# A change to a kernel

A Trainium2 kernel in Tile for eight cores. Each change is traced through the code before it is run; then its result is given, and at the end why.

## The inputs

From the reference program:

~~~python
kernel_name = 'mk_seq_preln_d2_jaxref_r8_c6674a'
~~~

The reference program's inputs, by name, type and shape, before any split over the cores:

~~~text
L0_attn_x: bfloat16 [32, 256, 128]
L0_attn_Wkqv: bfloat16 [16, 128, 264]
L0_attn_bkqv: bfloat16 [16, 264]
L0_attn_Wp: bfloat16 [128, 128]
L0_attn_bp: bfloat16 [128]
L0_ffn_gate_w: bfloat16 [16, 128]
L0_ffn_e_bias: bfloat16 [16]
L0_ffn_gate_proj: bfloat16 [16, 64, 128]
L0_ffn_up_proj: bfloat16 [16, 64, 128]
L0_ffn_down_proj: bfloat16 [16, 128, 64]
L0_ffn_shared_gate_w: bfloat16 [64, 128]
L0_ffn_shared_up_w: bfloat16 [64, 128]
L0_ffn_shared_down_w: bfloat16 [128, 64]
L1_attn_wq: bfloat16 [128, 128]
L1_attn_wk: bfloat16 [128, 128]
L1_attn_wv: bfloat16 [128, 128]
L1_attn_wo: bfloat16 [128, 128]
L1_ffn_w1: bfloat16 [128, 512]
L1_ffn_b1: bfloat16 [512]
L1_ffn_w2: bfloat16 [512, 128]
L1_ffn_b2: bfloat16 [128]
~~~

## The kernel

This version passes the check below.

~~~python
import math
from concourse import mybir
import concourse.bass as bass
dt = mybir.dt
A = mybir.AluOpType
AF = mybir.ActivationFunctionType
AX = mybir.AxisListType
BF = dt.bfloat16
F32 = dt.float32
NB = 4
NT = 2
H = 16
def input_shard_spec():
    return {"L0_attn_x": (("core_a", "core_b", "hbm"), None, None)}
def kernel(tc, ins, outs):
    nc = tc.nc
    V, S, G, T = nc.vector, nc.scalar, nc.gpsimd, nc.tensor
    out = outs[0]
    from contextlib import ExitStack
    with ExitStack() as es:
        es.enter_context(nc.allow_low_precision(reason="bf16 operands"))
        wp = es.enter_context(tc.sbuf_pool(name="w", bufs=1))
        sb = es.enter_context(tc.sbuf_pool(name="sb", bufs=2))
        ps = es.enter_context(tc.psum_pool(name="ps", bufs=1))
        def big(name="big"):
            return ps.tile([128, 1024], F32, name=name, tag="big", bufs=2)
        def qs(name="qs", dtype=F32):
            return ps.tile([128, 512 if dtype == F32 else 1024], dtype, name=name, tag="qs", bufs=2)
        def sm(name="sm", dtype=F32):
            return ps.tile([128, 512 if dtype == F32 else 1024], dtype, name=name, tag="sm", bufs=1)
        def acc(name="acc"):
            return ps.tile([128, 512], F32, name=name, tag="acc", bufs=1)
        nc.scalar.preload_act_table_set("exp_and_others")
        x0 = wp.tile([128, NB, NT, 128], BF, name="x0")
        xin = ins["L0_attn_x"].rearrange("b (t p) d -> p b t d", p=128)
        wkqv = sb.tile([128, H, 264], BF, name="wkqv", tag="hp", bufs=2)
        wsrc = ins["L0_attn_Wkqv"].rearrange("h d e -> d h e")
        nc.sync.dma_start(out=x0[:, 0:2], in_=xin[:, 0:2])
        nc.sync.dma_start(out=wkqv[:, 0:4], in_=wsrc[:, 0:4])
        bq = wp.tile([16, 264], BF, name="bq")
        nc.sync.dma_start(out=bq[:], in_=ins["L0_attn_bkqv"][:, :])
        nc.sync.dma_start(out=wkqv[:, 4:8], in_=wsrc[:, 4:8])
        nc.sync.dma_start(out=x0[:, 2:4], in_=xin[:, 2:4])
        nc.sync.dma_start(out=wkqv[:, 8:12], in_=wsrc[:, 8:12])
        nc.sync.dma_start(out=wkqv[:, 12:16], in_=wsrc[:, 12:16])
        bvr = wp.tile([1, 144], BF, name="bvr")
        G.memset(bvr[:], 0.0)
        nc.sync.dma_start(out=bvr[:, 0:128].rearrange("p (h e) -> p h e", e=8),
                          in_=ins["L0_attn_bkqv"][:, 256:264].unsqueeze(0))
        wpj = wp.tile([128, 128], BF, name="wpj")
        nc.sync.dma_start(out=wpj[:], in_=ins["L0_attn_Wp"][:, :])
        bpr = wp.tile([1, 128], BF, name="bpr")
        nc.sync.dma_start(out=bpr[:], in_=ins["L0_attn_bp"][:].unsqueeze(0))
        gwn = wp.tile([16, 128], BF, name="gwn")
        nc.sync.dma_start(out=gwn[:], in_=ins["L0_ffn_gate_w"][:, :])
        b1n = wp.tile([4, 128], BF, name="b1n")
        nc.sync.dma_start(out=b1n[:], in_=ins["L1_ffn_b1"].rearrange("(c p) -> c p", p=128))
        ebr = wp.tile([128, 16], BF, name="ebr")
        nc.sync.dma_start(out=ebr[:], in_=ins["L0_ffn_e_bias"][:].unsqueeze(0).to_broadcast([128, 16]))
        gpn = sb.tile([128, 8, 128], BF, name="gpn", tag="z2", bufs=3)
        nc.sync.dma_start(out=gpn[:], in_=ins["L0_ffn_gate_proj"].rearrange("(a e) i h -> (e i) a h", e=2))
        upn = sb.tile([128, 8, 128], BF, name="upn", tag="z2", bufs=3)
        nc.sync.dma_start(out=upn[:], in_=ins["L0_ffn_up_proj"].rearrange("(a e) i h -> (e i) a h", e=2))
        dpn = sb.tile([128, 16, 64], BF, name="dpn", tag="z2", bufs=3)
        nc.sync.dma_start(out=dpn[:], in_=ins["L0_ffn_down_proj"].rearrange("e h i -> h e i"))
        sgu = wp.tile([128, 128], BF, name="sgu")
        nc.sync.dma_start(out=sgu[0:64], in_=ins["L0_ffn_shared_gate_w"][:, :])
        nc.sync.dma_start(out=sgu[64:128], in_=ins["L0_ffn_shared_up_w"][:, :])
        sdn = wp.tile([128, 64], BF, name="sdn")
        nc.sync.dma_start(out=sdn[:], in_=ins["L0_ffn_shared_down_w"][:, :])
        wl1 = wp.tile([128, 4, 128], BF, name="wl1")
        for i, n in enumerate(("wq", "wk", "wv", "wo")):
            nc.sync.dma_start(out=wl1[:, i], in_=ins["L1_attn_" + n][:, :])
        w1 = wp.tile([128, 512], BF, name="w1")
        nc.sync.dma_start(out=w1[:], in_=ins["L1_ffn_w1"][:, :])
        w2 = wp.tile([128, 4, 128], BF, name="w2")
        nc.sync.dma_start(out=w2[:], in_=ins["L1_ffn_w2"].rearrange("(c p) d -> p c d", p=128))
        b2r = wp.tile([1, 128], BF, name="b2r")
        nc.sync.dma_start(out=b2r[:], in_=ins["L1_ffn_b2"][:].unsqueeze(0))
        ident = wp.tile([128, 128], BF, name="ident")
        G.memset(ident[:], 1.0)
        G.affine_select(ident[:], ident[:], pattern=[[1, 128]], compare_op=A.is_equal, fill=0.0,
                        base=0, channel_multiplier=-1)
        ones = wp.tile([1, 256], BF, name="ones")
        G.memset(ones[:], 1.0)
        mhalf = wp.tile([128, 2], F32, name="mhalf")
        G.memset(mhalf[:], -0.5)
        epsb = wp.tile([128, 1], F32, name="epsb")
        V.memset(epsb[:], 1e-5)
        warm = wp.tile([128, 512], BF, name="warm")
        V.memset(warm[:], 0.0)
        pwarm = big("pwarm")
        for i in range(9):
            T.matmul(pwarm[:, 0:512], lhsT=warm[:, 0:128], rhs=warm[:])
        lastact = [None]
        fence = {}
        def act_last(i):
            lastact[0] = i
        def after(f, kind):
            if kind not in fence:
                fence[kind] = lastact[0]
            if fence[kind] is None:
                return f()
            with tc.issue_after(fence[kind].ins):
                return f()
        def ln_stats(xt, b0, nb):
            st = sb.tile([128, nb, NT, 6], F32, name="st", bufs=4)
            mv = sb.tile([128, nb, NT, 2], F32, name="mv", bufs=4)
            for b in range(nb):
                for t in range(NT):
                    V.bn_stats(st[:, b, t], xt[:, b0 + b, t])
            for b in range(nb):
                for t in range(NT):
                    V.bn_aggr(mv[:, b, t], st[:, b, t])
            return mv
        def rstd_pool(mv):
            rs = sb.tile([128, NT], F32, name="rs", bufs=4)
            G.tensor_scalar(rs[:], mv[:, 0, :, 1], 1e-5, None, A.add)
            G.tensor_tensor(rs[:], rs[:], mhalf[:], A.pow)
            return rs
        def ln_apply(xt, b, mv, rs, xT, neng, ceng, pt):
            xh = sb.tile([128, NT, 128], BF, name="xh", bufs=3)
            if neng == "act":
                nb_ = sb.tile([128, NT], F32, name="nb_", bufs=3)
                V.scalar_tensor_tensor(nb_[:], mv[:, :, 0], -1.0, rs, A.mult, A.mult)
            for t in range(NT):
                if neng == "act":
                    S.activation(xh[:, t], xt[:, b, t], AF.Identity, bias=nb_[:, t:t + 1], scale=rs[:, t:t + 1])
                else:
                    neng.tensor_scalar(xh[:, t], xt[:, b, t], mv[:, t, 0:1], rs[:, t:t + 1], A.subtract, A.mult)
            for t in range(NT):
                T.transpose(pt[:, 128 * t:128 * t + 128], xh[:, t], ident[:])
            (S.copy if ceng == "act" else V.tensor_copy)(xT[:, 256 * b:256 * b + 256], pt[:, 0:256])
        def layernorm_T(xt, b, xT, neng=None, ceng="dve"):
            mv = ln_stats(xt, b, 1)
            rs = rstd_pool(mv)
            ln_apply(xt, b, mv[:, 0], rs[:], xT, neng or V, ceng, sm("pt", BF))
        x1T = wp.tile([128, 1024], BF, name="x1T")
        for b0 in (0, 2):
            mv = ln_stats(x0, b0, 2)
            rs = sb.tile([128, 2, NT], F32, name="rs0")
            G.tensor_scalar(rs[:], mv[:, :, :, 1], 1e-5, None, A.add)
            powi = G.tensor_tensor(rs[:], rs[:], mhalf[:].unsqueeze(2).to_broadcast([128, 2, NT]), A.pow)
            for b in (b0, b0 + 1):
                ln_apply(x0, b, mv[:, b - b0], rs[:, b - b0], x1T, V, "act", qs("pt0", BF))
        mh = wp.tile([128, H, 128], BF, name="mh")
        qb = wp.tile([128, H], F32, name="qb")
        bqT = wp.tile([128, H], BF, name="bqT")
        pbq = qs("pbq", BF)
        T.transpose(pbq[:, 0:16], bq[:, 128:256], ident[0:16, 0:16])
        V.tensor_copy(bqT[:], pbq[:, 0:16])
        wT = sb.tile([128, H, 2, 128], BF, name="wT", tag="hp", bufs=2)
        def prep_m(g):
            pw = big("pw")
            pwb = pw[:].bitcast(BF)
            for j in range(4):
                for s in range(2):
                    o = (j * 2 + s) * 128
                    T.transpose(pwb[:, o:o + 128], wkqv[:, 4 * g + j, 128 * s:128 * s + 128], ident[:])
            wTg = wT[:, 4 * g:4 * g + 4].rearrange("p a s d -> p (a s d)")
            V.tensor_copy(wTg, pwb[:, 0:1024])
            pm = big("pm")
            for j in range(4):
                h = 4 * g + j
                T.matmul(pm[:, 128 * j:128 * j + 128], lhsT=wT[:, h, 1], rhs=wT[:, h, 0])
            for j in range(4):
                h = 4 * g + j
                T.matmul(pm[:, 512 + j:513 + j], lhsT=wT[:, h, 0], rhs=bqT[:, h:h + 1])
            S.copy(mh[:, 4 * g:4 * g + 4].rearrange("p a d -> p (a d)"), pm[:, 0:512])
            V.tensor_copy(qb[:, 4 * g:4 * g + 4], pm[:, 512:516])
        wv0 = wp.tile([128, 144], BF, name="wv0")
        def prep_v():
            V.tensor_copy(wv0[:, 0:128].rearrange("p (h e) -> p h e", e=8), wkqv[:, :, 256:264])
            V.tensor_copy(wv0[:, 128:144], qb[:])
        ebl = wp.tile([128, NB, NT, H], F32, name="ebl")
        rsum = wp.tile([128, NB * NT], F32, name="rsum")
        va = wp.tile([128, NB, NT, H, 9], BF, name="va")
        lrec = wp.tile([128, NB, NT, H], F32, name="lrec")
        x1 = wp.tile([128, NB, NT, 128], F32, name="x1")
        x2T = wp.tile([128, 1024], BF, name="x2T")
        scale = 1.0 / math.sqrt(128.0)
        def l0_v(b, safe=False):
            pv = qs("pv")
            p3 = pv[:, 0:288].rearrange("p (t c) -> p t c", t=NT)
            for t in range(NT):
                tok = slice(256 * b + 128 * t, 256 * b + 128 * t + 128)
                T.matmul(p3[:, t], lhsT=x1T[:, tok], rhs=wv0[:], start=True, stop=False)
                T.matmul(p3[:, t], lhsT=ones[:, 0:128], rhs=bvr[:], start=False, stop=True)
            pvv = p3[:, :, 0:128].rearrange("p t (h e) -> p t h e", e=8)
            if safe:
                V.tensor_copy(va[:, b, :, :, 0:8], pvv)
                G.memset(va[:, b, :, :, 8:9], 1.0)
            else:
                S.activation(ebl[:, b], p3[:, :, 128:144], AF.Exp, scale=scale)
                V.tensor_tensor(va[:, b, :, :, 0:8], pvv, ebl[:, b].unsqueeze(3).to_broadcast([128, NT, H, 8]), A.mult)
                G.tensor_copy(va[:, b, :, :, 8:9], ebl[:, b].unsqueeze(3))
        qTs = {}
        def l0_q(b, g, safe=False):
            if g == 0:
                qTs[b] = sb.tile([128, H, 256], BF, name="qT", tag="qT", bufs=2)
            qT = qTs[b]
            for k in range(2):
                h0 = 4 * g + 2 * k
                pq = qs("pq")
                for j in range(2):
                    T.matmul(pq[:, 256 * j:256 * j + 256], lhsT=mh[:, h0 + j], rhs=x1T[:, 256 * b:256 * b + 256])
                if safe:
                    V.tensor_tensor(qT[:, h0:h0 + 2], pq[:].rearrange("p (j n) -> p j n", j=2),
                                    qb[:, h0:h0 + 2].unsqueeze(2).to_broadcast([128, 2, 256]), A.add)
                else:
                    (S.copy if g % 2 == 1 and k == 1 else V.tensor_copy)(qT[:, h0:h0 + 2].rearrange("p j n -> p (j n)"), pq[:])
        def l0_attention(b):
            qT = qTs[b]
            p0 = sb.tile([128, H, 256], BF, name="p0", tag="hp", bufs=2)
            p1 = sb.tile([128, H, 128], BF, name="p1", tag="zc", bufs=2)
            po = acc("po")
            def av(hs):
                for h in hs:
                    T.matmul(po[:, 9 * h:9 * h + 9], lhsT=p0[:, h, 0:128], rhs=va[:, b, 0, h], start=(h == 0), stop=False)
                    o = 144 + 9 * h
                    T.matmul(po[:, o:o + 9], lhsT=p0[:, h, 128:256], rhs=va[:, b, 0, h], start=False, stop=False)
                    T.matmul(po[:, o:o + 9], lhsT=p1[:, h], rhs=va[:, b, 1, h], start=False, stop=(h == H - 1))
            for g in range(4):
                pS = big("pS")
                for k in range(2):
                    h0 = 4 * g + 2 * k
                    T.matmul(pS[:, 512 * k:512 * k + 512], lhsT=x1T[:, 256 * b:256 * b + 128], rhs=qT[:, h0:h0 + 2, :])
                act_last(S.activation(p0[:, 4 * g:4 * g + 4].rearrange("p a n -> p (a n)"), pS[:], AF.Exp, scale=scale))
                G.affine_select(p0[:, 4 * g:4 * g + 4, 0:128], p0[:, 4 * g:4 * g + 4, 0:128],
                                pattern=[[0, 4], [1, 128]], compare_op=A.is_ge, fill=0.0, base=0, channel_multiplier=-1)
                if g % 2 == 1:
                    h0 = 4 * (g - 1)
                    pS = big("pS1")
                    for k in range(2):
                        T.matmul(pS[:, 512 * k:512 * k + 512], lhsT=x1T[:, 256 * b + 128:256 * b + 256],
                                 rhs=qT[:, h0 + 4 * k:h0 + 4 * k + 4, 128:256])
                    act_last(S.activation(p1[:, h0:h0 + 8].rearrange("p a n -> p (a n)"), pS[:], AF.Exp, scale=scale))
                    G.affine_select(p1[:, h0:h0 + 8], p1[:, h0:h0 + 8],
                                    pattern=[[0, 8], [1, 128]], compare_op=A.is_ge, fill=0.0, base=0, channel_multiplier=-1)
                if b + 1 < NB:
                    if g == 0:
                        l0_v(b + 1)
                    l0_q(b + 1, g)
                if g == 2:
                    av(range(0, 8))
            av(range(8, 16))
            l0_finish(b, po)
        def l0_finish(b, po):
            po4 = po[:, 0:288].rearrange("p (a e) -> p a e", e=9)
            lr = lrec[:, b].rearrange("p t h -> p (t h)")
            V.reciprocal(lr, po4[:, :, 8])
            sa = sb.tile([128, NT, 128], BF, name="sa")
            V.tensor_tensor(sa[:].rearrange("p t (h e) -> p (t h) e", e=8), po4[:, :, 0:8],
                            lr.unsqueeze(2).to_broadcast([128, 32, 8]), A.mult)
            proj_residual(sa, b, wpj, bpr, x0, x1)
            layernorm_T(x1, b, x2T, V)
        def proj_residual(sa, b, w, brow, xi, xo):
            pt = sm("ptp", BF)
            for t in range(NT):
                T.transpose(pt[:, 128 * t:128 * t + 128], sa[:, t], ident[:])
            saT = sb.tile([128, 256], BF, name="saT")
            V.tensor_copy(saT[:], pt[:, 0:256])
            pp = sm("pp")
            for t in range(NT):
                o = pp[:, 128 * t:128 * t + 128]
                T.matmul(o, lhsT=saT[:, 128 * t:128 * t + 128], rhs=w, start=True, stop=brow is None)
                if brow is not None:
                    T.matmul(o, lhsT=ones[:, 0:128], rhs=brow[:], start=False, stop=True)
            V.tensor_tensor(xo[:, b].rearrange("p t d -> p (t d)"), xi[:, b].rearrange("p t d -> p (t d)"), pp[:, 0:256], A.add)
        tri4 = wp.tile([128, 4, 4], F32, name="tri4")
        V.memset(tri4[:], 0.0)
        for g in range(1, 4):
            V.memset(tri4[:, g, 0:g], 1.0)
        zfill = wp.tile([128, 16], F32, name="zfill")
        for e in range(16):
            V.memset(zfill[:, e:e + 1], -1e-30 * (e + 1))
        selp = wp.tile([16, 8, 2, 64], BF, name="selp")
        with tc.issue_after(powi.ins):
            G.memset(selp[:], 1.0)
        G.affine_select(selp[:].rearrange("p a j i -> p (a j) i"), selp[:].rearrange("p a j i -> p (a j) i"),
                        pattern=[[1, 16], [0, 64]], compare_op=A.is_equal, fill=0.0, base=0, channel_multiplier=-1)
        bdm = wp.tile([128, 4, 9], F32, name="bdm")
        V.memset(bdm[:], 0.0)
        for j in range(4):
            V.memset(bdm[32 * j:32 * j + 32, j, :], 1.0)
        wTt = wp.tile([16, 1024], BF, name="wTt")
        gwT = wp.tile([128, 16], BF, name="gwT")
        def router(c, safe=False):
            NT = 4
            pl = sm("pl")
            for t in range(NT):
                T.matmul(pl[:, 16 * t:16 * t + 16], lhsT=x2T[:, 512 * c + 128 * t:512 * c + 128 * t + 128], rhs=gwT[:])
            sc = sb.tile([128, NT, 16], F32, name="sc")
            f = lambda a: a[:].rearrange("p t e -> p (t e)")
            if safe:
                S.activation(f(sc), pl[:, 0:64], AF.Exp, scale=-1.0)
                V.tensor_scalar(f(sc), f(sc), 1.0, None, A.add)
                V.reciprocal(f(sc), f(sc))
            else:
                S.activation(f(sc), pl[:, 0:64], AF.Tanh, scale=0.5)
                V.tensor_scalar(f(sc), f(sc), 0.5, 0.5, A.mult, A.add)
            ch = sb.tile([128, NT, 16], F32, name="ch")
            V.tensor_tensor(ch[:], sc[:], ebr[:].unsqueeze(1).to_broadcast([128, NT, 16]), A.add)
            c4 = ch[:].rearrange("p t (g j k) -> p (t g) j k", j=2, k=2)
            hi = sb.tile([128, 16, 2], F32, name="hi")
            lo = sb.tile([128, 16, 2], F32, name="lo")
            V.tensor_tensor(hi[:], c4[:, :, :, 0], c4[:, :, :, 1], A.max)
            V.tensor_tensor(lo[:], c4[:, :, :, 0], c4[:, :, :, 1], A.min)
            t1 = sb.tile([128, 3, 16], F32, name="t1")
            V.tensor_tensor(t1[:, 0], hi[:, :, 0], hi[:, :, 1], A.max)
            V.tensor_tensor(t1[:, 1], hi[:, :, 0], hi[:, :, 1], A.min)
            V.tensor_tensor(t1[:, 2], lo[:, :, 0], lo[:, :, 1], A.max)
            V.tensor_tensor(t1[:, 1], t1[:, 1], t1[:, 2], A.max)
            gs = sb.tile([128, NT, 4], F32, name="gs")
            V.tensor_tensor(gs[:].rearrange("p t g -> p (t g)"), t1[:, 0], t1[:, 1], A.add)
            cm = sb.tile([128, NT, 4, 4], F32, name="cm")
            ce = sb.tile([128, NT, 4, 4], F32, name="ce")
            mine = gs[:].unsqueeze(3).to_broadcast([128, NT, 4, 4])
            other = gs[:].unsqueeze(2).to_broadcast([128, NT, 4, 4])
            V.tensor_tensor(cm[:], other, mine, A.is_gt)
            V.tensor_tensor(ce[:], other, mine, A.is_equal)
            V.tensor_tensor(ce[:], ce[:], tri4[:].unsqueeze(1).to_broadcast([128, NT, 4, 4]), A.mult)
            V.tensor_tensor(cm[:], cm[:], ce[:], A.add)
            rk = sb.tile([128, NT, 4], F32, name="rk")
            V.tensor_reduce(rk[:].rearrange("p t g -> p (t g)"), cm[:].rearrange("p t g k -> p (t g) k"), AX.X, A.add)
            gm = sb.tile([128, NT, 4], dt.uint32, name="gm")
            V.tensor_scalar(gm[:], rk[:], 2.0, None, A.is_lt)
            tp = sb.tile([128, NT, 16], F32, name="tp")
            V.tensor_copy(tp[:], zfill[:].unsqueeze(1).to_broadcast([128, NT, 16]))
            gmf = sb.tile([128, NT, 16], dt.uint32, name="gmf")
            V.tensor_copy(gmf[:].rearrange("p t (g k) -> p (t g) k", k=4),
                          gm[:].rearrange("p t g -> p (t g)").unsqueeze(2).to_broadcast([128, 16, 4]))
            V.copy_predicated(f(tp), f(gmf), f(ch))
            m8 = sb.tile([128, NT, 8], F32, name="m8")
            rp = sb.tile([128, NT, 16], F32, name="rp")
            for t in range(NT):
                V.max(m8[:, t], tp[:, t])
            V.tensor_copy(m8[:, :, 4:8], m8[:, :, 0:1].to_broadcast([128, NT, 4]))
            wr = sb.tile([128, NT, 16], F32, name="wr")
            for t in range(NT):
                q8 = sb.tile([128, 16], F32, name="q8", bufs=4)
                V.match_replace(out=q8[:], in_to_replace=m8[:, t], in_values=tp[:, t], imm_value=1e30)
                V.tensor_scalar(rp[:, t], q8[:], 1e29, None, A.is_ge)
            V.tensor_tensor(f(wr), f(sc), f(rp), A.mult)
            sm_ = sb.tile([128, NT], F32, name="sm_")
            V.tensor_reduce(rsum[:, 4 * c:4 * c + 4], wr[:], AX.X, A.add)
            V.tensor_scalar(sm_[:], rsum[:, 4 * c:4 * c + 4], 1e-20, None, A.add)
            V.reciprocal(sm_[:], sm_[:])
            V.tensor_scalar(sm_[:], sm_[:], 2.5, None, A.mult)
            wb = sb.tile([128, NT, 16], BF, name="wb")
            V.tensor_tensor(wb[:], wr[:], sm_[:].unsqueeze(2).to_broadcast([128, NT, 16]), A.mult)
            yield
            pt = sm("ptw", BF)
            for t in range(NT):
                T.transpose(pt[0:16, 128 * t:128 * t + 128], wb[:, t], ident[:])
            S.copy(wTt[:, 512 * c:512 * c + 512], pt[0:16, 0:512])
        guT = wp.tile([128, 2, 8, 128], BF, name="guT")
        sguT = wp.tile([128, 128], BF, name="sguT")
        dT = wp.tile([128, 8, 128], BF, name="dT")
        sdT = wp.tile([64, 128], BF, name="sdT")
        wl1T = wp.tile([128, 4, 128], BF, name="wl1T")
        b1T = wp.tile([128, 4], F32, name="b1T")
        def prep_router():
            pt = sm("ptg", BF)
            T.transpose(pt[:, 0:16], gwn[:], ident[0:16, 0:16])
            T.transpose(pt[:, 16:20], b1n[:], ident[0:4, 0:4])
            V.tensor_copy(gwT[:], pt[:, 0:16])
            V.tensor_copy(b1T[:], pt[:, 16:20])
        def prep_moe():
            for s, src in ((0, gpn), (1, upn)):
                pt = qs("ptm", BF)
                for a in range(8):
                    T.transpose(pt[:, 128 * a:128 * a + 128], src[:, a], ident[:])
                V.tensor_copy(guT[:, s].rearrange("p a d -> p (a d)"), pt[:])
            pt = qs("ptm", BF)
            for a in range(8):
                T.transpose(pt[:, 128 * a:128 * a + 128], dpn[:, 2 * a:2 * a + 2].rearrange("p e i -> p (e i)"), ident[:])
            V.tensor_copy(dT[:].rearrange("p a d -> p (a d)"), pt[:])
            pt = qs("ptm", BF)
            T.transpose(pt[:, 0:128], sgu[:], ident[:])
            T.transpose(pt[0:64, 128:256], sdn[:], ident[:])
            for i in range(4):
                T.transpose(pt[:, 256 + 128 * i:384 + 128 * i], wl1[:, i], ident[:])
            V.tensor_copy(sguT[:], pt[:, 0:128])
            V.tensor_copy(sdT[:], pt[0:64, 128:256])
            V.tensor_copy(wl1T[:].rearrange("p a d -> p (a d)"), pt[:, 256:768])
        x2 = wp.tile([128, NB, NT, 128], F32, name="x2")
        x3T = wp.tile([128, 1024], BF, name="x3T")
        def moe(c, filler=None, mid=None):
            tok = slice(512 * c, 512 * c + 512)
            hT = sb.tile([128, 9, 512], BF, name="hT", tag="hp", bufs=2)
            wbs = sb.tile([128, 8, 512], BF, name="wbs", tag="qT", bufs=2)
            for a in (8, 0, 1, 2, 3, 4, 5, 6, 7):
                pg = big("pg")
                n = 128 if a < 8 else 64
                if a < 8:
                    T.matmul(pg[:, 0:512], lhsT=guT[:, 0, a], rhs=x2T[:, tok])
                    T.matmul(pg[:, 512:1024], lhsT=guT[:, 1, a], rhs=x2T[:, tok])
                else:
                    T.matmul(pg[0:64, 0:512], lhsT=sguT[:, 0:64], rhs=x2T[:, tok])
                    T.matmul(pg[0:64, 512:1024], lhsT=sguT[:, 64:128], rhs=x2T[:, tok])
                sg = sb.tile([128, 512], BF, name="sg", bufs=4)
                act_last(after(lambda: S.activation(sg[0:n], pg[0:n, 0:512], AF.Silu), "silu"))
                if a < 8:
                    pw = qs("pwb")
                    T.matmul(pw[:], lhsT=selp[:, a].rearrange("p j i -> p (j i)"), rhs=wTt[:, tok])
                    S.copy(wbs[:, a], pw[:])
                    h1 = sb.tile([128, 512], BF, name="h1", bufs=4)
                    V.tensor_tensor(h1[:], sg[:], pg[:, 512:1024], A.mult)
                    (G if a % 2 == 0 and a < 7 else V).tensor_tensor(hT[:, a], h1[:], wbs[:, a], A.mult)
                else:
                    V.tensor_tensor(hT[0:64, a], sg[0:64], pg[0:64, 512:1024], A.mult)
                if filler is not None:
                    filler()
            if mid is not None:
                mid()
            for bb in range(2):
                b = 2 * c + bb
                py = acc("py")
                for t in range(NT):
                    o = py[:, 128 * t:128 * t + 128]
                    tt = slice(256 * bb + 128 * t, 256 * bb + 128 * t + 128)
                    T.matmul(o, lhsT=hT[0:64, 8, tt], rhs=sdT[:], start=True, stop=False)
                    for a in range(8):
                        T.matmul(o, lhsT=hT[:, a, tt], rhs=dT[:, a], start=False, stop=(a == 7))
                V.tensor_tensor(x2[:, b].rearrange("p t d -> p (t d)"), x1[:, b].rearrange("p t d -> p (t d)"), py[:, 0:256], A.add)
                layernorm_T(x2, b, x3T, "act", "act")
        call = wp.tile([128, NB, NT, 32], F32, name="call")
        fq = [wp.tile([128, NT, 16, 32], BF, name=f"fq{i}") for i in range(2)]
        fk = [wp.tile([128, NT, 16, 32], BF, name=f"fk{i}") for i in range(2)]
        for i in range(2):
            with tc.issue_after(powi.ins):
                G.memset(fq[i][:, :, :, 15:32], 0.0)
            with tc.issue_after(powi.ins):
                G.memset(fk[i][:, :, :, 15:32], 0.0)
            with tc.issue_after(powi.ins):
                G.memset(fq[i][:, :, :, 14:15], 1.0)
            with tc.issue_after(powi.ins):
                G.memset(fk[i][:, :, :, 14:15], 1.0)
        v9 = wp.tile([128, NB, NT, H, 9], BF, name="v9")
        nv9 = wp.tile([128, NB, NT, H, 9], BF, name="nv9")
        with tc.issue_after(powi.ins):
            G.memset(v9[:, :, :, :, 8:9], 1.0)
        with tc.issue_after(powi.ins):
            G.memset(nv9[:, :, :, :, 8:9], -1.0)
        lrec1 = wp.tile([128, NB, NT, H], F32, name="lrec1")
        fqT = wp.tile([128, NB, 4, 256], BF, name="fqT")
        fkT = wp.tile([128, NB, 4, 256], BF, name="fkT")
        gbd = wp.tile([128, NB, 4, 36], BF, name="gbd")
        x3 = wp.tile([128, NB, NT, 128], F32, name="x3")
        x4T = wp.tile([128, 1024], BF, name="x4T")
        def l1_features_gen(b):
            Fq, Fk = fq[b % 2], fk[b % 2]
            pqkv = big("pqkv")
            p3 = pqkv[:].rearrange("p (t c) -> p t c", t=NT)
            for t in range(NT):
                T.matmul(p3[:, t, 0:384], lhsT=x3T[:, 256 * b + 128 * t:256 * b + 128 * t + 128],
                         rhs=wl1T[:, 0:3].rearrange("p a d -> p (a d)"))
            qkv = sb.tile([128, NT, 384], F32, name="qkv", bufs=2)
            S.copy(qkv[:], p3[:, :, 0:384])
            vv = qkv[:, :, 256:384].rearrange("p t (h e) -> p t h e", e=8)
            G.tensor_copy(v9[:, b, :, :, 0:8], vv)
            G.tensor_scalar(nv9[:, b, :, :, 0:8], vv, -1.0, 0.0, A.mult, A.add)
            sq = sb.tile([128, NT, 32, 8], F32, name="sq", tag="sq", bufs=2)
            S.activation(sq[:].rearrange("p t h e -> p t (h e)"), qkv[:, :, 0:256], AF.Square)
            yield
            n2 = sb.tile([128, NT, 32], F32, name="n2")
            V.tensor_reduce(n2[:].rearrange("p t h -> p (t h)"), sq[:].rearrange("p t h e -> p (t h) e"), AX.X, A.add)
            c = call[:, b]
            V.tensor_scalar(c, n2[:], -1.0, 1.0, A.mult, A.add)
            al = sb.tile([128, NT, 32], F32, name="al")
            V.reciprocal(al[:], c)
            yield
            qh = sb.tile([128, NT, 32, 8], BF, name="qh")
            V.tensor_tensor(qh[:], qkv[:, :, 0:256].rearrange("p t (h e) -> p t h e", e=8),
                            al[:].unsqueeze(3).to_broadcast([128, NT, 32, 8]), A.mult)
            G.tensor_copy(Fq[:, :, :, 0:8], qh[:, :, 0:16])
            G.tensor_scalar(Fk[:, :, :, 0:8], qh[:, :, 16:32], -4.0, 0.0, A.mult, A.add)
            sq2 = sb.tile([128, NT, 32, 8], F32, name="sq2", tag="sq", bufs=2)
            G.tensor_tensor(sq2[:], qh[:], qh[:], A.mult)
            V.tensor_reduce(n2[:].rearrange("p t h -> p (t h)"), sq2[:].rearrange("p t h e -> p (t h) e"), AX.X, A.add)
            yield
            aa = sb.tile([128, NT, 32, 2], F32, name="aa")
            V.tensor_tensor(aa[:, :, 0:16, 0], n2[:, :, 0:16], c[:, :, 0:16], A.mult)
            V.tensor_copy(aa[:, :, 0:16, 1], al[:, :, 0:16])
            V.scalar_tensor_tensor(aa[:, :, 16:32, 1], n2[:, :, 16:32], 2.0, c[:, :, 16:32], A.mult, A.mult)
            V.tensor_scalar(aa[:, :, 16:32, 0], al[:, :, 16:32], 2.0, None, A.mult)
            hb = sb.tile([128, NT, 32, 2], BF, name="hb")
            lb = sb.tile([128, NT, 32, 2], BF, name="lb")
            V.tensor_copy(hb[:], aa[:])
            V.tensor_tensor(lb[:], aa[:], hb[:], A.subtract)
            for k in range(2):
                G.tensor_copy(Fq[:, :, :, 8 + 3 * k:11 + 3 * k:2], hb[:, :, 0:16, k:k + 1].to_broadcast([128, NT, 16, 2]))
                G.tensor_copy(Fk[:, :, :, 8 + 3 * k:10 + 3 * k], hb[:, :, 16:32, k:k + 1].to_broadcast([128, NT, 16, 2]))
            G.tensor_copy(Fq[:, :, :, 9:13:3], lb[:, :, 0:16])
            G.tensor_copy(Fk[:, :, :, 10:14:3], lb[:, :, 16:32])
            for F, FT in ((Fq, fqT), (Fk, fkT)):
                yield
                pt = qs("ptf", BF)
                for g in range(4):
                    for t in range(NT):
                        T.transpose(pt[:, 256 * g + 128 * t:256 * g + 128 * t + 128],
                                    F[:, t, 4 * g:4 * g + 4].rearrange("p h r -> p (h r)"), ident[:])
                (V.tensor_copy if F is Fq else S.copy)(FT[:, b].rearrange("p g n -> p (g n)"), pt[:])
            yield
            pg = qs("pgb")
            for g in range(4):
                for t in range(NT):
                    T.matmul(pg[:, 36 * g:36 * g + 36], lhsT=Fk[:, t, 4 * g:4 * g + 4].rearrange("p h r -> p (h r)"),
                             rhs=v9[:, b, t, 4 * g:4 * g + 4].rearrange("p h e -> p (h e)"), start=(t == 0), stop=(t == 1))
            V.tensor_tensor(gbd[:, b], pg[:, 0:144].rearrange("p (g c) -> p g c", g=4),
                            bdm[:].rearrange("p j e -> p (j e)").unsqueeze(1).to_broadcast([128, 4, 36]), A.mult)
        unit = [0]
        def l1_attention(b, filler):
            po = acc("po1")
            for g in range(4):
                for t in range(NT):
                    T.matmul(po[:, 144 * t + 36 * g:144 * t + 36 * g + 36], lhsT=fqT[:, b, g, 128 * t:128 * t + 128],
                             rhs=gbd[:, b, g], start=(g == 0 and t == 0), stop=False)
            def av(hp, tT):
                for k in range(2):
                    h = 2 * hp + k
                    for t in range(NT):
                        for m in range(NT):
                            T.matmul(po[:, 144 * t + 9 * h:144 * t + 9 * h + 9], lhsT=tT[:, k, m, 128 * t:128 * t + 128],
                                     rhs=nv9[:, b, m, h], start=False, stop=(h == H - 1 and t == 1 and m == 1))
            pend = []
            for hp in range(8):
                pz = big("pz")
                for k in range(2):
                    h = 2 * hp + k
                    g, j = h // 4, h % 4
                    for m in range(NT):
                        T.matmul(pz[:, 512 * k + 256 * m:512 * k + 256 * m + 256],
                                 lhsT=fkT[32 * j:32 * j + 32, b, g, 128 * m:128 * m + 128],
                                 rhs=fqT[32 * j:32 * j + 32, b, g, :])
                tT = sb.tile([128, 2, NT, 256], BF, name="tT", bufs=4)
                tt = tT[:].rearrange("p h m n -> p (h m n)")
                u = unit[0]
                unit[0] += 1
                kind = (2, 0, 2, 0, 2, 0, 2, 1)[u % 8]
                if kind == 0:
                    z2 = sb.tile([128, 1024], F32, name="z2", tag="z2", bufs=3)
                    S.activation(z2[:], pz[:], AF.Square)
                    after(lambda: S.activation(tt, z2[:], AF.Sqrt, bias=neg1[:]), "sqrt")
                elif kind == 1:
                    u_ = sb.tile([128, 1024], BF, name="u_", bufs=2)
                    V.tensor_scalar(u_[:], pz[:], -1.0, 0.0, A.add, A.max)
                    y_ = sb.tile([128, 1024], BF, name="y_", bufs=2)
                    V.tensor_scalar(y_[:], u_[:], 2.0, None, A.add)
                    z2 = sb.tile([128, 1024], BF, name="z2", tag="z2", bufs=3)
                    V.tensor_tensor(z2[:], y_[:], u_[:], A.mult)
                    after(lambda: S.activation(tt, z2[:], AF.Sqrt, bias=tiny[:]), "sqrt")
                else:
                    zc = sb.tile([128, 1024], F32, name="zc", tag="zc", bufs=2)
                    V.tensor_scalar(zc[:], pz[:], 1.0, None, A.max)
                    z2 = sb.tile([128, 1024], F32, name="z2", tag="z2", bufs=3)
                    G.tensor_tensor(z2[:], zc[:], zc[:], A.mult)
                    after(lambda: S.activation(tt, z2[:], AF.Sqrt, bias=neg1[:]), "sqrt")
                pend.append((hp, tT))
                if len(pend) > 2:
                    av(*pend.pop(0))
                filler()
            for p in pend:
                av(*p)
            return l1_norm(b, po)
        def l1_norm(b, po):
            po4 = po[:, 0:288].rearrange("p (a e) -> p a e", e=9)
            lr = lrec1[:, b].rearrange("p t h -> p (t h)")
            V.reciprocal(lr, po4[:, :, 8])
            sa = sb.tile([128, NT, 128], BF, name="sa")
            V.tensor_tensor(sa[:].rearrange("p t (h e) -> p (t h) e", e=8), po4[:, :, 0:8],
                            lr.unsqueeze(2).to_broadcast([128, 32, 8]), A.mult)
            return sa
        def l1_post_gen(b, sa, dst):
            proj_residual(sa, b, wl1T[:, 3], None, x2, x3)
            yield
            layernorm_T(x3, b, x4T, "act", "act")
            yield
            yield from ffn_gen(b, dst)
        neg1 = wp.tile([128, 1], F32, name="neg1")
        V.memset(neg1[:], -1.0 + 1e-6)
        tiny = wp.tile([128, 1], F32, name="tiny")
        V.memset(tiny[:], 1e-6)
        YW = NT * 128 + 1
        yo = wp.tile([128, NB, YW], BF, name="yo")
        with tc.issue_after(powi.ins):
            G.memset(yo[:, :, YW - 1:YW], 0.0)
        every = wp.tile([128, NB, 8, YW], BF, name="every")
        def ffn_gen(b, dst):
            tb = slice(256 * b, 256 * b + 256)
            rT = sb.tile([128, 4, 256], BF, name="rT")
            ph2 = [qs("ph"), qs("ph")]
            for c in range(4):
                T.matmul(ph2[c // 2][:, 256 * (c % 2):256 * (c % 2) + 256], lhsT=w1[:, 128 * c:128 * c + 128], rhs=x4T[:, tb])
            for c in range(4):
                if c % 2:
                    S.activation(rT[:, c], ph2[c // 2][:, 256 * (c % 2):256 * (c % 2) + 256], AF.Relu, bias=b1T[:, c:c + 1])
                else:
                    V.tensor_scalar(rT[:, c], ph2[c // 2][:, 256 * (c % 2):256 * (c % 2) + 256], b1T[:, c:c + 1], 0.0, A.add, A.max)
            yield
            py = qs("py2")
            for t in range(NT):
                o = py[:, 128 * t:128 * t + 128]
                for c in range(4):
                    T.matmul(o, lhsT=rT[:, c, 128 * t:128 * t + 128], rhs=w2[:, c], start=(c == 0), stop=False)
                T.matmul(o, lhsT=ones[:, 0:128], rhs=b2r[:], start=False, stop=True)
            V.tensor_tensor(dst[:, b, 0:256], x3[:, b].rearrange("p t d -> p (t d)"), py[:, 0:256], A.add)
        onesq = wp.tile([128, 128], BF, name="onesq")
        with tc.issue_after(powi.ins):
            G.memset(onesq[:], 1.0)
        bad = wp.tile([128, 1], dt.int32, name="bad")
        def guard():
            okm = sb.tile([128, 1032], BF, name="okm", tag="sq", bufs=2)
            o = 0
            for src, n, tests in ((lrec[:].rearrange("p b t h -> p (b t h)"), 128, ((1e-20, A.is_ge), (1e20, A.is_le))),
                                  (ebl[:].rearrange("p b t h -> p (b t h)"), 128, ((1e-8, A.is_ge), (1e8, A.is_le))),
                                  (call[:].rearrange("p b t h -> p (b t h)"), 256, ((-1.0, A.is_le), (-1e6, A.is_ge))),
                                  (rsum[:], 8, ((1e-3, A.is_ge),))):
                for v, op in tests:
                    G.tensor_scalar(okm[:, o:o + n], src, v, 1.0, op, A.mult)
                    o += n
            pk = qs("pk")
            for i in range(3):
                T.matmul(pk[:, 0:344], lhsT=onesq[:], rhs=okm[:, 344 * i:344 * i + 344], start=(i == 0), stop=(i == 2))
            cnt = sb.tile([128, 1], F32, name="cnt")
            V.tensor_reduce(cnt[:], pk[:, 0:344], AX.X, A.add)
            V.tensor_scalar(yo[:, 1, YW - 1:YW], cnt[:], 128.0 * 1032.0 - 0.5, None, A.is_lt)
        def l0_safe(b):
            l0_v(b, True)
            for g in range(4):
                l0_q(b, g, True)
            qT = qTs[b]
            po = acc("po")
            for t in range(NT):
                for h in range(H):
                    pS = qs("pSs")
                    T.matmul(pS[:, 0:256], lhsT=qT[:, h, 128 * t:128 * t + 128], rhs=x1T[:, 256 * b:256 * b + 256])
                    s_ = sb.tile([128, 256], F32, name="s_", tag="sq", bufs=2)
                    S.copy(s_[:], pS[:, 0:256])
                    G.affine_select(s_[:], s_[:], pattern=[[-1, 256]], compare_op=A.is_ge, fill=-3e38,
                                    base=128 * t, channel_multiplier=1)
                    nm = sb.tile([128, 1], F32, name="nm")
                    V.tensor_reduce(nm[:], s_[:], AX.X, A.max)
                    V.tensor_scalar(nm[:], nm[:], -scale, None, A.mult)
                    pr = sb.tile([128, 256], BF, name="pr", tag="saT")
                    S.activation(pr[:], s_[:], AF.Exp, scale=scale, bias=nm[:])
                    av_rows(po, t, h, pr, va[:, b])
            l0_finish(b, po)
        def av_rows(po, t, h, pr, v):
            pt = sm("pts", BF)
            for m in range(NT):
                T.transpose(pt[:, 128 * m:128 * m + 128], pr[:, 128 * m:128 * m + 128], ident[:])
            pT = sb.tile([128, 256], BF, name="pT", tag="sa")
            V.tensor_copy(pT[:], pt[:, 0:256])
            o = 144 * t + 9 * h
            for m in range(NT):
                T.matmul(po[:, o:o + 9], lhsT=pT[:, 128 * m:128 * m + 128], rhs=v[:, m, h],
                         start=(t == 0 and h == 0 and m == 0), stop=(t == 1 and h == H - 1 and m == 1))
        def l1_safe(b, identf, selc):
            pqkv = big("pqkv")
            p3 = pqkv[:].rearrange("p (t c) -> p t c", t=NT)
            for t in range(NT):
                T.matmul(p3[:, t, 0:384], lhsT=x3T[:, 256 * b + 128 * t:256 * b + 128 * t + 128],
                         rhs=wl1T[:, 0:3].rearrange("p a d -> p (a d)"))
            V.tensor_copy(v9[:, b, :, :, 0:8], p3[:, :, 256:384].rearrange("p t (h e) -> p t h e", e=8))
            n2 = sb.tile([128, NT, 32], F32, name="n2")
            c = sb.tile([128, NT, 32], F32, name="al")
            FT = []
            for k in range(2):
                F = sb.tile([128, NT, 16, 32], F32, name="Fs", tag="zc", bufs=2)
                V.memset(F[:].rearrange("p t h r -> p (t h r)"), 0.0)
                qk = p3[:, :, 128 * k:128 * k + 128].rearrange("p t (h e) -> p t h e", e=8)
                sq = sb.tile([128, NT, 16, 8], F32, name="sqs", tag="sq", bufs=2)
                V.tensor_copy(F[:, :, :, 0:8], qk)
                V.tensor_tensor(sq[:], F[:, :, :, 0:8], F[:, :, :, 0:8], A.mult)
                n_ = n2[:, :, 16 * k:16 * k + 16]
                for t in range(NT):
                    V.tensor_reduce(n2[:, t, 16 * k:16 * k + 16], sq[:, t], AX.X, A.add)
                V.tensor_scalar(c[:, :, 16 * k:16 * k + 16], n_, -1.0, 1.0, A.mult, A.add)
                V.memset(F[:, :, :, 8 + (1 - k):9 + (1 - k)], 1.0)
                V.tensor_copy(F[:, :, :, 8 + k:9 + k], n_.unsqueeze(3))
                if k == 1:
                    V.tensor_scalar(F[:, :, :, 0:8], F[:, :, :, 0:8], -2.0, None, A.mult)
                    V.tensor_copy(F[:, :, :, 10:11], c[:, :, 16:32].unsqueeze(3))
                fT = sb.tile([128, 4, 256], F32, name="fTs", tag="z2", bufs=3)
                for g in range(4):
                    pt = sm("ptf")
                    for t in range(NT):
                        T.transpose(pt[:, 128 * t:128 * t + 128], F[:, t, 4 * g:4 * g + 4].rearrange("p h r -> p (h r)"), identf)
                    S.copy(fT[:, g], pt[:, 0:256])
                FT.append(fT)
            fqs, fks = FT
            po = acc("po1")
            for t in range(NT):
                for h in range(H):
                    g, j = h // 4, h % 4
                    r = slice(32 * j, 32 * j + 32)
                    pz = qs("pzs")
                    T.matmul(pz[:, 0:256], lhsT=fqs[r, g, 128 * t:128 * t + 128], rhs=fks[r, g])
                    T.matmul(pz[:, 256:512], lhsT=selc[r], rhs=fks[r, g])
                    ds = sb.tile([128, 256], F32, name="ds", tag="sg", bufs=4)
                    V.tensor_scalar(ds[:], pz[:, 256:512], c[:, t, h:h + 1], 1e-6, A.mult, A.max)
                    V.reciprocal(ds[:], ds[:])
                    rs = sb.tile([128, 256], F32, name="rss", tag="h1", bufs=4)
                    V.tensor_tensor(ds[:], ds[:], pz[:, 0:256], A.mult)
                    V.tensor_scalar(ds[:], ds[:], 0.0, None, A.max)
                    S.activation(rs[:], ds[:], AF.Sqrt)
                    V.tensor_scalar(ds[:], ds[:], 1.0, None, A.add)
                    S.activation(ds[:], ds[:], AF.Sqrt)
                    V.tensor_tensor(rs[:], rs[:], ds[:], A.add)
                    nm = sb.tile([128, 1], F32, name="nm")
                    V.tensor_reduce(nm[:], rs[:], AX.X, A.min)
                    V.reciprocal(rs[:], rs[:])
                    V.tensor_scalar(rs[:], rs[:], nm[:], None, A.mult)
                    pr = sb.tile([128, 256], BF, name="pr", tag="saT")
                    V.tensor_tensor(pr[:], rs[:], rs[:], A.mult)
                    av_rows(po, t, h, pr, v9[:, b])
            return l1_norm(b, po)
        def fallback():
            identf = sb.tile([128, 128], F32, name="identf", tag="qh")
            V.tensor_copy(identf[:], ident[:])
            selc = sb.tile([128, 128], F32, name="selc", tag="qh")
            G.memset(selc[:], 0.0)
            for j in range(4):
                G.affine_select(selc[:], selc[:], pattern=[[0, 128]], compare_op=A.not_equal, fill=1.0,
                                base=-(32 * j + 10), channel_multiplier=1)
            for b in range(NB):
                l0_safe(b)
            for c in range(2):
                drain([router(c, True)])
                moe(c)
            for b in range(NB):
                sa = l1_safe(b, identf[:], selc)
                drain([l1_post_gen(b, sa, yo)])
        fgen = {b: l1_features_gen(b) for b in range(NB)}
        def step(gens):
            def run():
                while gens:
                    try:
                        next(gens[0])
                        return
                    except StopIteration:
                        gens.pop(0)
            return run
        def drain(gens):
            for g in gens:
                for _ in g:
                    pass
        for g in range(4):
            prep_m(g)
            l0_q(0, g)
        prep_v()
        l0_v(0)
        prep_router()
        r = [router(0), router(1)]
        for b in range(NB):
            l0_attention(b)
            if b == 0:
                prep_moe()
            if b == 1:
                next(r[0])
            if b == 2:
                drain([r[0]])
        next(r[1])
        moe(0, mid=lambda: drain([r[1]]))
        gens = [fgen[0], fgen[1]]
        moe(1, step(gens))
        drain(gens)
        od = out.rearrange("(r b) (t p) d -> p b r t d", b=NB, p=128)
        def send(cc, b):
            cc.remote_dma_broadcast_einops(every[:, b], yo[:, b], remote_sem=cc.sems[b], repeat="R p f -> S p R f")
        def receive(cc, b):
            cc.wait_inc(cc.sems[b], 16, acquire=[every[:, b]])
            for t in range(NT):
                nc.sync.dma_start(out=od[:, b, :, t], in_=every[:, b, :, 128 * t:128 * t + 128])
        with tc.collective(replica_groups=[list(range(8))], shared_outs=[every[:]], sems=NB) as cc:
            post = []
            for b in range(NB):
                gens = post + ([fgen[2], fgen[3]] if b == 0 else [])
                sa = l1_attention(b, step(gens))
                drain(gens)
                post = [l1_post_gen(b, sa, yo)]
                if b == 0:
                    guard()
                else:
                    send(cc, b - 1)
            drain(post)
            send(cc, NB - 1)
            receive(cc, 0)
            receive(cc, 1)
            V.tensor_reduce(bad[:], every[:, 1, :, YW - 1], AX.X, A.max)
            flag = nc.values_load(bad[0:1, 0:1], min_val=0, max_val=1)
            receive(cc, 2)
            receive(cc, 3)
        with tc.If(flag > 0):
            fence.update(silu=None, sqrt=None)
            fallback()
            with tc.collective(replica_groups=[list(range(8))], shared_outs=[every[:]], sems=NB) as cc:
                for b in range(NB):
                    send(cc, b)
                for b in range(NB):
                    receive(cc, b)
~~~

## The check

Each version is built for the chip and then run in the instruction-level simulator with its race detector on. The run must end, and the outputs must be finite and agree with the reference within bounds. A version can fail by a data race, a semaphore race, a deadlock, NaN or inf, wrong values, a read of memory that it has not written, or a refusal by the build. The simulator fills memory that was never written with NaN and refuses most reads of bytes that still belong to an earlier tile. Tile gives a tile its slot at its first write; tiles of one tag take their slots in the order in which the code first writes them, while other ready work may be reordered; a deadlock over slots is found when the kernel is built.

## Change 1, to the kernel above

~~~diff
--- before.py
+++ after.py
@@ -115,7 +115,7 @@
             return mv
         def rstd_pool(mv):
             rs = sb.tile([128, NT], F32, name="rs", bufs=4)
-            G.tensor_scalar(rs[:], mv[:, 0, :, 1], 1e-5, None, A.add)
+            V.tensor_scalar(rs[:], mv[:, 0, :, 1], 1e-5, None, A.add)
             G.tensor_tensor(rs[:], rs[:], mhalf[:], A.pow)
             return rs
         def ln_apply(xt, b, mv, rs, xT, neng, ceng, pt):
@@ -139,7 +139,7 @@
         for b0 in (0, 2):
             mv = ln_stats(x0, b0, 2)
             rs = sb.tile([128, 2, NT], F32, name="rs0")
-            G.tensor_scalar(rs[:], mv[:, :, :, 1], 1e-5, None, A.add)
+            V.tensor_scalar(rs[:], mv[:, :, :, 1], 1e-5, None, A.add)
             powi = G.tensor_tensor(rs[:], rs[:], mhalf[:].unsqueeze(2).to_broadcast([128, 2, NT]), A.pow)
             for b in (b0, b0 + 1):
                 ln_apply(x0, b, mv[:, b - b0], rs[:, b - b0], x1T, V, "act", qs("pt0", BF))
@@ -149,7 +149,6 @@
         pbq = qs("pbq", BF)
         T.transpose(pbq[:, 0:16], bq[:, 128:256], ident[0:16, 0:16])
         V.tensor_copy(bqT[:], pbq[:, 0:16])
-        wT = sb.tile([128, H, 2, 128], BF, name="wT", tag="hp", bufs=2)
         def prep_m(g):
             pw = big("pw")
             pwb = pw[:].bitcast(BF)
@@ -157,15 +156,16 @@
                 for s in range(2):
                     o = (j * 2 + s) * 128
                     T.transpose(pwb[:, o:o + 128], wkqv[:, 4 * g + j, 128 * s:128 * s + 128], ident[:])
-            wTg = wT[:, 4 * g:4 * g + 4].rearrange("p a s d -> p (a s d)")
+            wT = sb.tile([128, 4, 2, 128], BF, name="wT", tag="sq", bufs=2)
+            wTg = wT[:].rearrange("p a s d -> p (a s d)")
             V.tensor_copy(wTg, pwb[:, 0:1024])
             pm = big("pm")
             for j in range(4):
                 h = 4 * g + j
-                T.matmul(pm[:, 128 * j:128 * j + 128], lhsT=wT[:, h, 1], rhs=wT[:, h, 0])
+                T.matmul(pm[:, 128 * j:128 * j + 128], lhsT=wT[:, j, 1], rhs=wT[:, j, 0])
             for j in range(4):
                 h = 4 * g + j
-                T.matmul(pm[:, 512 + j:513 + j], lhsT=wT[:, h, 0], rhs=bqT[:, h:h + 1])
+                T.matmul(pm[:, 512 + j:513 + j], lhsT=wT[:, j, 0], rhs=bqT[:, h:h + 1])
             S.copy(mh[:, 4 * g:4 * g + 4].rearrange("p a d -> p (a d)"), pm[:, 0:512])
             V.tensor_copy(qb[:, 4 * g:4 * g + 4], pm[:, 512:516])
         wv0 = wp.tile([128, 144], BF, name="wv0")
@@ -209,7 +209,7 @@
                                     qb[:, h0:h0 + 2].unsqueeze(2).to_broadcast([128, 2, 256]), A.add)
                 else:
                     (S.copy if g % 2 == 1 and k == 1 else V.tensor_copy)(qT[:, h0:h0 + 2].rearrange("p j n -> p (j n)"), pq[:])
-        def l0_attention(b):
+        def l0_attention(b, hook=None):
             qT = qTs[b]
             p0 = sb.tile([128, H, 256], BF, name="p0", tag="hp", bufs=2)
             p1 = sb.tile([128, H, 128], BF, name="p1", tag="zc", bufs=2)
@@ -237,8 +237,10 @@
                     act_last(S.activation(p1[:, h0:h0 + 8].rearrange("p a n -> p (a n)"), pS[:], AF.Exp, scale=scale))
                     G.affine_select(p1[:, h0:h0 + 8], p1[:, h0:h0 + 8],
                                     pattern=[[0, 8], [1, 128]], compare_op=A.is_ge, fill=0.0, base=0, channel_multiplier=-1)
+                if hook is not None:
+                    hook(g)
                 if b + 1 < NB:
-                    if g == 0:
+                    if g == 2:
                         l0_v(b + 1)
                     l0_q(b + 1, g)
                 if g == 2:
@@ -618,7 +620,7 @@
                                   (call[:].rearrange("p b t h -> p (b t h)"), 256, ((-1.0, A.is_le), (-1e6, A.is_ge))),
                                   (rsum[:], 8, ((1e-3, A.is_ge),))):
                 for v, op in tests:
-                    G.tensor_scalar(okm[:, o:o + n], src, v, 1.0, op, A.mult)
+                    V.tensor_scalar(okm[:, o:o + n], src, v, 1.0, op, A.mult)
                     o += n
             pk = qs("pk")
             for i in range(3):
@@ -747,15 +749,20 @@
             for g in gens:
                 for _ in g:
                     pass
-        for g in range(4):
+        def hook0(g):
+            if g < 2:
+                prep_m(g + 2)
+                l0_q(0, g + 2)
+            if g == 1:
+                prep_v()
+                l0_v(0)
+                prep_router()
+        for g in range(2):
             prep_m(g)
             l0_q(0, g)
-        prep_v()
-        l0_v(0)
-        prep_router()
         r = [router(0), router(1)]
         for b in range(NB):
-            l0_attention(b)
+            l0_attention(b, hook0 if b == 0 else None)
             if b == 0:
                 prep_moe()
             if b == 1:
~~~

### Trace

1. The diff, hunk by hunk.
- `rstd_pool`: the `1e-5` add moves from G to V; it touches `rs` (tag `rs`, bufs 4) and `mv`.
- First layernorm loop: the same move for `rs0`; `powi` stays on G.
- The `wT` allocation of [128,16,2,128] under tag `hp` goes away.
- `prep_m`: allocates `wT` [128,4,2,128] BF under tag `sq`, bufs 2; the index `h` becomes `j` in both matmul groups.
- `l0_attention` gains `hook=None`.
- The hook is called after the exps of each g; `l0_v(b + 1)` moves from g==0 to g==2.
- `guard`: the `okm` tests move from G to V.
- Driver: `hook0` carries `prep_m(2..3)`, `l0_q(0,2..3)`, `prep_v`, `l0_v(0)` and `prep_router`; only g=0,1 run before the attention.

2. Operands of the moved adds. `V.tensor_scalar(rs[:], mv[:, 0, :, 1], 1e-5, None, A.add)` has one SBUF input, one SBUF output, both F32, starting at partition 0, with an immediate scalar. The passing code already uses the same form: `V.tensor_scalar(sm_[:], rsum[...], 1e-20, None, A.add)`. The pow on G then reads V's output. The edge is cross-engine through the tile `rs`, and Tile tracks that read-after-write on tile accesses. `mv` is written by `V.bn_aggr`, now the same engine as its reader; the Trainium skill's VectorE page warns that the DRAIN does not make this safe without a wait. Is that wait present? No manual critical section surrounds these lines, so the generated semaphores cover it, as for `V.reciprocal(sm_[:], sm_[:])`. It closes.

3. Does `powi` still come out well-formed? It is the second trip's pow (b0=2), waiting on V's add, which waits on `bn_aggr` and the `x0[:, 2:4]` DMA. The memsets behind `tc.issue_after(powi.ins)` are on G. Could V's add wait on one of them? Its inputs are only `mv`, and `rs0` has two slots for two tiles. No cycle.

4. `wT` indices. The local tile holds four heads. The transposes fill `o = (j*2+s)*128`, j=0..3, s=0..1, that is 1024 bf16 columns; `wTg` is `p (a s d)` = 4*2*128 = 1024. Column block (j,s) lands in `wT[:, j, s]`. `pm[:, 128j]` uses `wT[:, j, 1]` and `wT[:, j, 0]`; `bqT[:, h]` keeps the global h. For g=3, j=3: h=15, `mh[:, 12:16]`, `qb[:, 12:16]`. Correct. Does another function read the old `wT`? The only printed users are in `prep_m`.

5. Tag `sq`. Bytes per partition: `wT` 4*2*128*2 = 2048; `sq` 2*32*8*4 = 2048; `okm` 1032*2 = 2064; `s_` 1024. The largest remains 2064, so there is no growth. Slots: prep_m(0) takes slot 0, (1) slot 1, (2) waits for the release of (0), whose last readers are its eight matmuls, all before prep_m(2) in the code. (3) likewise waits on (1). `l1_features_gen` comes much later. No slot wait points forward.

6. Tag `hp`. Formerly `wkqv` and `wT` held both slots; now `wkqv` holds one and `p0(0)` takes the other at g=0. `wkqv` is still read during attention 0: prep_m(2) in hook(0), prep_m(3) and `prep_v` in hook(1). The third tile is `p0(1)`, first written at b=1, g=0, after all those readers in the code. Could `p0(0)` have needed the slot of `wkqv`? Two slots exist and only one is taken, so no. The maximum is `hT`, 9*512*2 = 9216, unchanged.

7. Attention 0 by hand. Before it: l0_q(0,0), l0_q(0,1) write heads 0-7 of `qT(0)`; `qTs[0]` is set at g==0, so `qT = qTs[b]` finds it.
- g=0: scores read heads 0-3. hook(0): prep_m(2), l0_q(0,2) writes heads 8-11. Then l0_q(1,0) makes `qT(1)`, the second slot of tag `qT`.
- g=1: scores read heads 4-7, then `pS1` reads heads 0-7. hook(1): prep_m(3), l0_q(0,3) writes heads 12-15, then prep_v, l0_v(0), prep_router. Then l0_q(1,1).
- g=2: scores read heads 8-11, written in hook(0). hook(2) does nothing. l0_v(1), l0_q(1,2), then `av(range(0,8))`.
- g=3: scores read heads 12-15; `pS1` with h0=8 reads 8-15; l0_q(1,3); `av(range(8,16))`.
Every head is written before it is read.

8. Is `va[:, 0]` written before `av` at g=2? l0_v(0) runs in hook(1) and writes columns 0:8 on V and 8:9 on G. It reads `wv0[:]`, filled by `prep_v` immediately before, which reads all of `qb`; the last part, `qb[:, 12:16]`, comes from prep_m(3) two calls earlier. `l0_v(1)` at g=2 also follows `prep_v`; had it stayed at g==0 it would have read an unwritten `wv0`. The move is what makes the hook legal. For b=1 and 2, l0_v(b+1) at g=2 precedes attention b+1's `av`. For b=3 the guard `b + 1 < NB` skips it.

9. `mh` for l0_q(1,g): group 2 comes from hook(0), group 3 from hook(1), both earlier. `x1T` is complete from the initial loop.

10. PSUM slots. `pw`, `pm`, `pS`, `pS1` share `big`, two slots of two banks; each is fully read before the next but one is opened. The hook stands after the exp that drains `pS`, so no `big` tile is held open across it. `qs` tiles are drained within their functions. `acc` `po` is first written at g=2, and no hook work runs with `po` open: hook(2) and hook(3) are empty. The total stays 4+2+1+1 = 8 banks. `ptg` in `sm` is released before `l0_finish` opens its own.

11. Accumulation groups. `po` uses `start=(h == 0)` once; the interleaved work writes other banks. The Trainium skill's PSUM page says a first matmul clears bits only in its own bank, so the group survives. `pm` columns 512-515 accumulate nothing.

12. Routers: `gwT` and `b1T` come from `prep_router` in attention 0; first read at `next(r[0])` after b==1. The fences: `fence["silu"]` is first read in `moe(0)`, after all exps are traced, and the moved `S.copy` calls are not fence targets.

13. `guard`: `V.tensor_scalar(okm[...], src, v, 1.0, op, A.mult)` has two immediates, F32 input and BF output of 0 or 1. The widths 128*2+128*2+256*2+8 = 1032 match 3*344. `okm` waits on `sq` slots whose users, fgen[2] and fgen[3], were drained before `guard()`. The count 128*1032 is unaffected, since the comparisons give the same values on V.

14. Weighing. No slot wait, unwritten read or changed value remains. The riskiest new access is `wv0` and `va` fed from the hook while the attention is running; `prep_v()` and `l0_v(0)` in hook(1), ahead of `av(range(0, 8))`, and `if g == 2: l0_v(b + 1)` placed after `prep_v()`, close it. The next riskiest is `wkqv` living on beside `p0`, closed by the slot that the old `wT` vacated. The forecast is a pass.

Verdict before the run: it passes the check (chance of passing: 93 in 100).

### Result

The version passed the check.

## Why change 1 passed

A near version deadlocked:

~~~text
concourse.bass_interp.DeadlockException: Deadlock detected!
Tile p0_372 (needed by I-378, InstActivation from kernel.py::228) is waiting for a slot of tag 'hp' of pool 'sb' (bufs=2); all of that tag's slots are held by wT_231, wkqv_105.
Tile pS1_423 (needed by I-424, InstMatmult from kernel.py::235) is waiting for a slot of tag 'big' of pool 'ps' (bufs=2); all of that tag's slots are held by pS_375, pS_418.
If the tiles on a line above must be live at the same time, raise bufs= for their tag or give some of them another tag.
[cut]
~~~

From that version to this one:

~~~diff
--- before.py
+++ after.py
@@ -150,5 +150,4 @@
         T.transpose(pbq[:, 0:16], bq[:, 128:256], ident[0:16, 0:16])
         V.tensor_copy(bqT[:], pbq[:, 0:16])
-        wT = sb.tile([128, H, 2, 128], BF, name="wT", tag="hp", bufs=2)
         def prep_m(g):
             pw = big("pw")
@@ -158,13 +157,14 @@
                     o = (j * 2 + s) * 128
                     T.transpose(pwb[:, o:o + 128], wkqv[:, 4 * g + j, 128 * s:128 * s + 128], ident[:])
-            wTg = wT[:, 4 * g:4 * g + 4].rearrange("p a s d -> p (a s d)")
+            wT = sb.tile([128, 4, 2, 128], BF, name="wT", tag="sq", bufs=2)
+            wTg = wT[:].rearrange("p a s d -> p (a s d)")
             V.tensor_copy(wTg, pwb[:, 0:1024])
             pm = big("pm")
             for j in range(4):
                 h = 4 * g + j
-                T.matmul(pm[:, 128 * j:128 * j + 128], lhsT=wT[:, h, 1], rhs=wT[:, h, 0])
+                T.matmul(pm[:, 128 * j:128 * j + 128], lhsT=wT[:, j, 1], rhs=wT[:, j, 0])
             for j in range(4):
                 h = 4 * g + j
-                T.matmul(pm[:, 512 + j:513 + j], lhsT=wT[:, h, 0], rhs=bqT[:, h:h + 1])
+                T.matmul(pm[:, 512 + j:513 + j], lhsT=wT[:, j, 0], rhs=bqT[:, h:h + 1])
             S.copy(mh[:, 4 * g:4 * g + 4].rearrange("p a d -> p (a d)"), pm[:, 0:512])
             V.tensor_copy(qb[:, 4 * g:4 * g + 4], pm[:, 512:516])
~~~

The weak point is tag `hp`, which has two slots. `wkqv` holds one until `prep_v` in `hook0(1)`, because prep_m(2) and prep_m(3) read it inside attention 0. The exp of g=0 writes `p0` before either hook runs, so `p0` needs the other slot at once. The line that keeps this right is `wT = sb.tile([128, 4, 2, 128], BF, name="wT", tag="sq", bufs=2)`: each `prep_m` takes its own tile under `sq`, and `hp` keeps one slot free.

In the near version one full-width `wT` stood in `hp`, written at prep_m(0) and still to be used by prep_m(2) and prep_m(3), which are traced after that exp. The message says so: `p0_372` waits for `hp`, "held by wT_231, wkqv_105". The exp I-378 is blocked, so `pS_375` (likely its g=0 input) is never drained. `pS_418`, likely the g=1 scores, holds the other `big` slot, and `pS1_423` waits as well. The `pw` of prep_m(3) comes behind `pS1` on `big`, so prep_m(3) cannot run and release `wT` and `wkqv`; that closes the cycle.

The deciding rule comes from the check and the message: a tile gets its slot at its first write and waits while its tag's slots are held. Under `sq`, prep_m(2) and prep_m(3) wait only for the eight matmuls each of prep_m(0) and prep_m(1), which are traced earlier.

On a chip. No chip run of this version is shown, and a pass in the simulator leaves that open.

The trace in hindsight. Step 6 decided it, with step 5: it counted `wkqv` and `p0(0)` as the two holders of `hp`, and step 5 showed that no `sq` wait points forward. The near version's message confirms that count from the other side. Two statements of step 12 are false. One is that `b1T` is first read at `next(r[0])`: the router reads only `gwT`, and `b1T` is first read later, in `ffn_gen`, so its write still comes first. The other is "after all exps are traced". `l0_safe` and the safe arm of `router` trace further exps in `fallback`, after `moe(0)`; the words hold for the main path, and the finding does not change. The recounted sums agree: 2048 and 2064 bytes for `sq`, 9216 for `hp`, 1032 columns for `okm`, 8 PSUM banks. The pass settles the doubts on slots, `wv0` and `va` for the build and simulator.

To carry over. When preparation work is moved inside a loop that allocates from the same slot tag, list the tiles of that tag that the moved work still reads and check that a slot is free at the loop's first write.
